# A change to a kernel

A Trainium2 kernel in Tile for eight cores. Each change is traced through the code before it is run; then its result is given, and at the end why.

## The inputs

From the reference program:

~~~python
kernel_name = 'mk_adaln_d1_jaxref_r4_8c4886'
_drawn_inputs = setup_float32
def setup_float32(seed: int=0):
    np.random.seed(seed)
    _w = jnp.asarray
    def _L0_attn_setup():
        import jax, jax.numpy as jnp
        import numpy as np
        B, S, D = (4, 512, 256)
        key = jax.random.key(0)
        k1, k2 = jax.random.split(key)
        x = jax.random.normal(k1, (B, S, D), dtype=jnp.float32)
        W = jax.random.normal(k2, (2 * D, D), dtype=jnp.float32) * 0.02
        return {'x': x, 'W': W}
    _L0_attn_in = _L0_attn_setup()
    def _L0_ffn_setup():
        import jax, jax.numpy as jnp
        import numpy as np
        H = 256
        I = 128
        E = 32
        TOP_K = 6
        N_GROUP = 8
        TOPK_GROUP = 4
        SCALE = 2.5
        N_SHARED = 2
        SI = I * N_SHARED
        B, S = (2, 256)
        key = jax.random.key(0)
        ks = jax.random.split(key, 8)
        x = jax.random.normal(ks[0], (B, S, H), jnp.float32)
        gate_weight = jax.random.normal(ks[1], (E, H), jnp.float32) * 0.02
        e_score_correction_bias = jax.random.normal(ks[2], (E,), jnp.float32) * 0.01
        experts_gate_up = jax.random.normal(ks[3], (E, 2 * I, H), jnp.float32) * 0.02
        experts_down = jax.random.normal(ks[4], (E, H, I), jnp.float32) * 0.02
        shared_gate_w = jax.random.normal(ks[5], (SI, H), jnp.float32) * 0.02
        shared_up_w = jax.random.normal(ks[6], (SI, H), jnp.float32) * 0.02
        shared_down_w = jax.random.normal(ks[7], (H, SI), jnp.float32) * 0.02
        return {'x': x, 'gate_weight': gate_weight, 'e_score_correction_bias': e_score_correction_bias, 'experts_gate_up': experts_gate_up, 'experts_down': experts_down, 'shared_gate_w': shared_gate_w, 'shared_up_w': shared_up_w, 'shared_down_w': shared_down_w}
    _L0_ffn_in = _L0_ffn_setup()
    _L0_c = _w((lambda *s: np.random.randn(*s).astype(np.float32) * 0.05)(8, 256))
    _L0_wmod = _w((lambda *s: np.random.randn(*s).astype(np.float32) * 0.05)(256, 6 * 256) * 256 ** (-0.5))
    _d = {'L0_attn_x': _L0_attn_in['x'], 'L0_attn_W': _L0_attn_in['W'], 'L0_ffn_gate_weight': _L0_ffn_in['gate_weight'], 'L0_ffn_e_score_correction_bias': _L0_ffn_in['e_score_correction_bias'], 'L0_ffn_experts_gate_up': _L0_ffn_in['experts_gate_up'], 'L0_ffn_experts_down': _L0_ffn_in['experts_down'], 'L0_ffn_shared_gate_w': _L0_ffn_in['shared_gate_w'], 'L0_ffn_shared_up_w': _L0_ffn_in['shared_up_w'], 'L0_ffn_shared_down_w': _L0_ffn_in['shared_down_w'], 'L0_c': _L0_c, 'L0_wmod': _L0_wmod}
    _x0 = _d['L0_attn_x']
    _d['L0_attn_x'] = jax.random.normal(jax.random.fold_in(jax.random.key(0), 1), (8, 512, 256), dtype=_x0.dtype)
    del _x0
    return _d
def setup_float32(seed=0):
    import zlib
    import numpy as np
    out = dict(_drawn_inputs(seed))
    spreads = {}
    factors = {'L0_ffn_gate_weight': 8.0,
     'L0_ffn_e_score_correction_bias': 8.0,
     'L0_ffn_experts_gate_up': 8.0,
     'L0_ffn_experts_down': 8.0,
     'L0_ffn_shared_gate_w': 8.0,
     'L0_ffn_shared_up_w': 8.0,
     'L0_ffn_shared_down_w': 8.0}
    for name, (base, spread) in spreads.items():
        noise = np.random.default_rng([zlib.crc32(name.encode()), seed]).standard_normal(out[name].shape)
        drawn = base * np.exp(spread * noise) if base else spread * noise
        out[name] = jnp.asarray(drawn.astype(out[name].dtype))
    for name, factor in factors.items():
        out[name] = (out[name] * factor).astype(out[name].dtype)
    return out
def setup_inputs():
    return {k: jnp.asarray(v).astype(jnp.bfloat16) for k, v in setup_float32(0).items()}
~~~

## The kernel

This version passes the check below.

~~~python
import contextlib
from concourse import mybir
import concourse.bass as bass
from concourse.masks import make_identity
ACT = mybir.ActivationFunctionType
OP = mybir.AluOpType
AX = mybir.AxisListType
bf = mybir.dt.bfloat16
f32 = mybir.dt.float32
hf = mybir.dt.float16
P = 128
D = 256
E = 32
NT = 4
EC = 8
TICK0 = 8600 % 3413
WARM = 160
POOL_UNITS = (1, 3, 5, 7, 9)
XN = hf
NUDGE = {
    190: 0.5, 207: -4, 230: -4, 235: -4, 268: -40, 282: 2, 286: 20, 293: 4, 340: 40, 344: 40, 722: 2, 734: 1, 744:
    -2, 749: -1, 754: -1, 764: 2, 774: -2, 779: -2,
}
SLACK = 350
FILLER = 1000
HOP = 200
class Ps:
    def __init__(self, pool, shape, dt, tag):
        self.args, self.tag, self.opened, self.t = (pool, shape, dt), tag, False, None
    def __call__(self):
        if self.t is None:
            pool, shape, dt = self.args
            self.t = pool.tile(shape, dt, name=self.tag, tag=self.tag)
        return self.t
class Op:
    def __init__(self, eng, dur, fn, prio, lat):
        self.eng, self.dur, self.fn, self.rank, self.prio, self.lat = eng, dur, fn, prio, prio, lat
        self.users, self.opens, self.ps = [], [], set()
class Plan:
    def __init__(self, slots):
        self.ops, self.writer, self.readers, self.slots = [], {}, {}, dict(slots)
    def op(self, eng, dur, fn, r=(), w=(), prio=0, lat=HOP):
        o = Op(eng, dur, fn, prio, lat)
        deps = set()
        for k in r:
            deps.add(self.writer[k])
            if isinstance(k, Ps):
                deps.update(x for x in self.readers.get(k, ()) if x.eng != eng)
        for k in w:
            if k in self.writer:
                deps.add(self.writer[k])
            deps.update(self.readers.get(k, ()))
        for k in r:
            self.readers.setdefault(k, []).append(o)
        for k in w:
            self.writer[k], self.readers[k] = o, []
        for k in (*r, *w):
            if isinstance(k, Ps) and k not in o.ps:
                o.ps.add(k)
                if not k.opened:
                    k.opened = True
                    o.opens.append(k)
        deps.discard(o)
        o.deps = deps
        for d in deps:
            d.users.append(o)
        o.idx = len(self.ops)
        o.prio += NUDGE.get(o.idx, 0)
        self.ops.append(o)
        return o
    def simulate(self, ops, reserved):
        ids = set(map(id, ops))
        left = {id(o): sum(id(d) in ids for d in o.deps) for o in ops}
        at = {id(o): 0 for o in ops}
        ps_left = {}
        for o in ops:
            for k in o.ps:
                ps_left[k] = ps_left.get(k, 0) + 1
        slots, free, freeing, started, log = dict(self.slots), {}, [], set(), []
        ready = [o for o in ops if not left[id(o)]]
        moe, t, cols = False, 0, {}
        def pe_rate(t):
            k = (t + TICK0) // 3413
            if cols.get(k - 1, 0) < 3060:
                return 0.833
            return 0.417 if cols.get(k - 2, 0) < 3060 else 0.513
        def duration(o):
            return o.dur * pe_rate(t) if o.eng == "PE" else o.dur
        def in_the_way(o):
            end = t + duration(o)
            for s, p in reserved.get(o.eng, ()):
                if t < s < end - SLACK and id(p) not in started and p is not o and p.prio < o.prio:
                    return s
            for p in ready:
                if p.eng == o.eng and p.prio < min(o.prio, 10) and t < at[id(p)] < end - SLACK:
                    return at[id(p)]
            return None
        while len(log) < len(ops):
            for f in [f for f in freeing if f[0] <= t]:
                freeing.remove(f)
                slots[f[1]] += 1
            nxt, best = [f[0] for f in freeing], None
            for o in sorted(ready, key=lambda o: (at[id(o)] if o.eng == "DMA" else o.prio, o.idx)):
                when = max(at[id(o)], free.get(o.eng, 0))
                if when > t:
                    nxt.append(when)
                    continue
                if any(slots[k.tag] < 1 for k in o.opens):
                    continue
                s = in_the_way(o)
                if s is not None:
                    nxt.append(s)
                    continue
                best = o
                break
            if best is None:
                t = min(x for x in nxt if x > t)
                continue
            o = best
            ready.remove(o)
            if o.rank >= FILLER and moe:
                log.append((t, None))
                for u in o.users:
                    left[id(u)] -= 1
                    if not left[id(u)]:
                        ready.append(u)
                continue
            moe = moe or 100 <= o.rank < FILLER
            started.add(id(o))
            for k in o.opens:
                slots[k.tag] -= 1
            dur = duration(o)
            if o.eng == "PE":
                k = int((t + TICK0) // 3413)
                cols[k] = cols.get(k, 0) + o.dur
            end = t + dur
            log.append((t, o))
            free[o.eng] = end
            for u in o.users:
                if id(u) not in ids:
                    continue
                at[id(u)] = max(at[id(u)], end if u.eng == o.eng == "PE" else end + o.lat)
                left[id(u)] -= 1
                if not left[id(u)]:
                    ready.append(u)
            for k in o.ps:
                ps_left[k] -= 1
                if not ps_left[k]:
                    freeing.append((end + HOP, k.tag))
        return log
    def run(self, urgent):
        need, todo = set(), [o for o in self.ops if o.rank < urgent]
        while todo:
            o = todo.pop()
            if o not in need:
                need.add(o)
                todo.extend(o.deps)
        reserved = {}
        for t, o in self.simulate([o for o in self.ops if o in need], {}):
            if o and o.rank < urgent:
                reserved.setdefault(o.eng, []).append((t, o))
        for t, o in self.simulate(self.ops, reserved):
            if o and o.fn:
                o.fn()
def input_shard_spec():
    a = ("core_a", "core_b", "hbm")
    return {"L0_attn_x": (a, None, None), "L0_c": (a, None)}
def kernel(tc, ins, outs):
    nc = tc.nc
    x = ins["L0_attn_x"][:]
    W = ins["L0_attn_W"][:]
    gw = ins["L0_ffn_gate_weight"][:]
    eb = ins["L0_ffn_e_score_correction_bias"][:]
    gu = ins["L0_ffn_experts_gate_up"][:].flatten_outer_dims()
    dn = ins["L0_ffn_experts_down"][:].flatten_outer_dims()
    sg = ins["L0_ffn_shared_gate_w"][:]
    su = ins["L0_ffn_shared_up_w"][:]
    sd = ins["L0_ffn_shared_down_w"][:]
    cvec = ins["L0_c"][:]
    wmod = ins["L0_wmod"][:]
    out = outs[0]
    EN = mybir.EngineType
    V, S, G, T = nc.vector, nc.scalar, nc.gpsimd, nc.tensor
    with (
        tc.sbuf_pool(name="cst", bufs=1) as cst,
        tc.sbuf_pool(name="wrk", bufs=2) as wrk,
        tc.psum_pool(name="ps", bufs=6) as pp,
        tc.psum_pool(name="pacc", bufs=2) as pacc,
        tc.tile_pool(name="dram", bufs=1, space=bass.MemoryType.DRAM) as dpool,
        tc.manual_schedule(engines={EN.PE, EN.Activation, EN.DVE, EN.Pool, EN.SP}),
    ):
        plan = Plan({"ps": 6, "acc": 1})
        op = plan.op
        def pst(shape, dt=f32):
            return Ps(pp, shape, dt, "ps")
        def sb(shape, dt, name):
            return cst.tile(shape, dt, name=name)
        def act_t(n, scaled=False):
            return 50 + 0.84 * n + (187 if scaled else 0)
        op("wz", 500, None, w=["wz"])
        def load(key, at, o, i, tr=False):
            if tr:
                nc.sync.dma_start_transpose(out=o, in_=i)
            else:
                nc.sync.dma_start(out=o, in_=i)
            op("load " + key, at, None, w=[key], lat=0)
        xs = [sb([P, 2, D], bf, f"xs{h}") for h in range(2)]
        ccol = sb([P, 2], bf, "ccol")
        wm = [sb([P, 2, 768], bf, f"wm{h}") for h in range(2)]
        wk = sb([P, 2, D], bf, "wk")
        wvT = sb([P, 2, D], bf, "wvT")
        gwT = sb([P, 2, E], bf, "gwT")
        eb_b = sb([P, E], bf, "eb_b")
        sgT = sb([P, 2, D], bf, "sgT")
        suT = sb([P, 2, D], bf, "suT")
        sdT = sb([P, 2, D], bf, "sdT")
        guT = [sb([P, 2, EC * 256], bf, f"guT{k}") for k in range(E // EC)]
        dnT = [sb([P, 1, EC * 256], bf, f"dnT{k}") for k in range(E // EC)]
        xr = x[0].rearrange("(h t p) d -> h p t d", p=P, h=2)
        wr = wmod.rearrange("(k p) (h n) -> h p k n", p=P, h=2)
        load("xs0", 2420, xs[0][:], xr[0])
        with nc.allow_non_contiguous_dma(reason="one vector of 256"):
            load("c", 2550, ccol[:], cvec[0].rearrange("(k p) -> p k", p=P))
        load("wm0", 3970, wm[0][:], wr[0])
        load("xs1", 4360, xs[1][:], xr[1])
        load("wk", 4760, wk[:], W[0:D, :].rearrange("(k p) n -> p k n", p=P))
        load("wvT", 5700, wvT[:], W[D : 2 * D, :], True)
        load("wm1", 6370, wm[1][:], wr[1])
        load("sgT", 7300, sgT[:], sg, True)
        load("suT", 7760, suT[:], su, True)
        load("gwT", 8500, gwT[:], gw, True)
        load("eb", 9000, eb_b[:], eb.unsqueeze(0).to_broadcast([P, E]))
        def dma(eng, dur, lat, dma_dur, done, fn, key, r=(), prio=0):
            op(eng, dur, fn, r=r, w=["issue " + key], prio=prio, lat=lat)
            op("DMA", dma_dur, None, r=["issue " + key], w=[key], prio=prio, lat=done)
        def load_tr(key, o, i, cols, prio, r=()):
            d = {512: 1154, 2048: 2072, 4096: 3864}[cols]
            dma(
                "SP", d, 1182 - d, 448 * cols / 512, 950,
                lambda: nc.sync.dma_start_transpose(out=o, in_=i), key, r, prio,
            )
        op("SP", 7400, None, w=["head"], prio=-1)
        def load_gu(k, prio):
            load_tr(f"gu{k}", guT[k][:], gu[k * EC * 256 : (k + 1) * EC * 256, :], 4096, prio, ["head"])
        def load_dn(k, prio):
            load_tr(f"dn{k}", dnT[k][:], dn[k * EC * 256 : (k + 1) * EC * 256, :], 2048, prio, ["head"])
        load_gu(0, 50)
        load_gu(1, 51)
        load_tr("sdT", sdT[:], sd, 512, 52, ["head"])
        load_gu(2, 53)
        load_gu(3, 54)
        load_dn(0, 55)
        wz = sb([P, P], bf, "wz")
        V.memset(wz[:], 0.0)
        mhalf = sb([P, 4], f32, "mhalf")
        V.memset(mhalf[:], -0.5)
        eps = sb([P, 1], f32, "eps")
        V.memset(eps[:], 1e-5)
        one = sb([P, 1], f32, "one")
        V.memset(one[:], 1.0)
        dum = sb([P, 1], f32, "dum")
        V.memset(dum[:], 0.0)
        dum2 = sb([P, 1], f32, "dum2")
        S.preload_act_table_set("natural_log_exp_and_others")
        S.activation(dum2[:], dum[:], ACT.Exp)
        identf = sb([P, P], f32, "identf")
        make_identity(nc, identf[:])
        identh = sb([P, P], hf, "identh")
        V.tensor_copy(identh[:], identf[:])
        identb = sb([P, P], bf, "identb")
        V.tensor_copy(identb[:], identf[:])
        cmask = sb([P, P], bf, "cmask")
        G.memset(cmask[:], 0.0)
        G.affine_select(
            out=cmask[:], in_=cmask[:], compare_op=OP.is_ge, fill=-1e30, base=0,
            pattern=[[-1, P]], channel_multiplier=1,
        )
        zi = sb([P, E], mybir.dt.int32, "zi")
        G.iota(zi[:], pattern=[[1, E]], base=0, channel_multiplier=0)
        zt = sb([P, E], f32, "zt")
        V.tensor_scalar(zt[:], zi[:], -1e-30, None, OP.mult)
        acc_ps = [Ps(pacc, [P, 2, D], f32, "acc")] + [Ps(pacc, [P, 1, D], f32, "acc") for _ in range(2)]
        acc_ps[0]()
        warm = acc_ps[1]()
        acc_ps[1].opened = True
        for _ in range(WARM):
            op(
                "PE", P, lambda: T.matmul(warm[:, 0, 0:P], lhsT=wz[:], rhs=wz[:], start=True, stop=True),
                r=["wz"], w=["fill"], prio=FILLER,
            )
        ce = sb([P, 2], f32, "ce")
        cr = sb([P, 2], f32, "cr")
        cs = sb([P, 2], hf, "cs")
        op("ACT", 95, lambda: S.activation(ce[:], ccol[:], ACT.Exp, scale=-1.0), r=["c"], w=["ce"])
        op("DVE", 70, lambda: V.tensor_scalar(ce[:], ce[:], 1.0, None, OP.add), r=["ce"], w=["ce"])
        op("DVE", 85, lambda: V.reciprocal(cr[:], ce[:]), r=["ce"], w=["cr"])
        op("DVE", 70, lambda: V.tensor_tensor(cs[:], cr[:], ccol[:], OP.mult), r=["cr", "c"], w=["cs"])
        mod = [sb([P, 6], f32, f"mod{h}") for h in range(2)]
        c1 = [sb([P, 2], f32, f"c1{h}") for h in range(2)]
        gp = [sb([P, 2], f32, f"gp{h}") for h in range(2)]
        gn = [sb([P, 2], f32, f"gn{h}") for h in range(2)]
        gcl = sb([P, 2], f32, "gcl")
        g16 = [sb([P, 2], hf, f"g16{h}") for h in range(2)]
        grow = [sb([P, D], f32, f"grow{h}") for h in range(2)]
        def modulation(h, prio, prio2):
            mps = pst([P, 6])
            def mm():
                for m in range(6):
                    for k in range(2):
                        T.matmul(
                            mps()[:, m : m + 1], lhsT=wm[h][:, k, m * P : (m + 1) * P], rhs=cs[:, k : k + 1],
                            start=(k == 0), stop=(k == 1),
                        )
            op("PE", 390 if h == 0 else 700, mm, r=[f"wm{h}", "cs"], w=[mps], prio=prio)
            op("ACT", 60, lambda: S.copy(mod[h][:], mps()[:]), r=[mps], w=[f"mod{h}"], prio=prio)
            op(
                "ACT", 150, lambda: S.activation(c1[h][:], mps()[:, 2:4], ACT.Identity, bias=one[:]),
                r=[mps], w=[f"c1{h}"], prio=prio,
            )
            g = mod[h][:, 4:6]
            lo, hi = f"lo{h}", f"hi{h}"
            def dve(fn, r, w):
                op("DVE", 70, fn, r=r, w=[w], prio=prio2)
            dve(lambda: V.tensor_scalar(gp[h][:], g, 0.25, None, OP.max), [f"mod{h}"], hi)
            dve(lambda: V.tensor_scalar(gn[h][:], g, -0.25, None, OP.min), [f"mod{h}"], lo)
            dve(lambda: V.scalar_tensor_tensor(gp[h][:], g, 0.0, gp[h][:], OP.is_ge, OP.mult), [hi], hi)
            dve(lambda: V.scalar_tensor_tensor(gn[h][:], g, 0.0, gn[h][:], OP.is_lt, OP.mult), [lo], lo)
            dve(lambda: V.tensor_tensor(g16[h][:], gp[h][:], gn[h][:], OP.add), [lo, hi], f"g16{h}")
            if h == 0:
                dve(lambda: V.tensor_tensor(gcl[:], gp[h][:], gn[h][:], OP.add), [lo, hi], "gcl")
            rps = pst([P, D])
            def row():
                for j in range(2):
                    T.matmul(
                        rps()[:, j * P : (j + 1) * P], lhsT=g16[h][:, j : j + 1].to_broadcast([P, P]),
                        rhs=identh[:], start=True, stop=True,
                    )
            op("PE", 256, row, r=[f"g16{h}"], w=[rps], prio=prio2)
            op("ACT", 264, lambda: S.copy(grow[h][:], rps()[:]), r=[rps], w=[f"grow{h}"], prio=prio2)
        hT = [[sb([P, 2 * P], hf, f"hT{h}{j}") for j in range(2)] for h in range(2)]
        qT = [[sb([P, 2 * P], hf, f"qT{h}{j}") for j in range(2)] for h in range(2)]
        vv = [sb([P, 2, D], hf, f"vv{h}") for h in range(2)]
        res = [sb([P, 2, D], f32, f"res{h}") for h in range(2)]
        x1 = [sb([P, D], f32, f"x1{t}") for t in range(NT)]
        h2T = [sb([P, 2, 2 * P], hf, f"h2T{h}") for h in range(2)]
        dg = sb([P, 2, P], hf, "dg")
        ebf = sb([P, E], f32, "ebf")
        def stats(src, keys, tag, prio):
            n = len(src)
            mv = sb([P, n, 2], f32, "mv" + tag)
            ve = sb([P, n], f32, "ve" + tag)
            rs = sb([P, n, 1], f32, "rs" + tag)
            for i in range(n):
                st = sb([P, 6], f32, f"st{tag}{i}")
                op("DVE", 335, lambda i=i, st=st: V.bn_stats(st[:], src[i]), r=[keys[i]], w=[f"st{tag}{i}"], prio=prio)
            for i in range(n):
                st = f"st{tag}{i}"
                op(
                    "DVE", 75, lambda i=i, st=st: V.bn_aggr(mv[:, i, :], st_tiles[st][:]),
                    r=[st], w=[f"mv{tag}{i}"], prio=prio,
                )
            if tag in ("a0", "a1", "b0"):
                op(
                    "ACT", 95, lambda: S.activation(ve[:], mv[:, :, 1], ACT.Ln, bias=eps[:]),
                    r=[f"mv{tag}{i}" for i in range(n)], w=["ve" + tag], prio=prio, lat=30,
                )
                op(
                    "ACT", 95, lambda: S.activation(rs[:, :, 0], ve[:], ACT.Exp, scale=-0.5),
                    r=["ve" + tag], w=["rs" + tag], prio=prio,
                )
            else:
                op(
                    "DVE", 70, lambda: V.tensor_scalar(ve[:], mv[:, :, 1], 1e-5, None, OP.add),
                    r=[f"mv{tag}{i}" for i in range(n)], w=["ve" + tag], prio=prio,
                )
                op(
                    "POOL", 505 if n == 1 else 664, lambda: G.tensor_tensor(rs[:, :, 0], ve[:], mhalf[:, 0:n], OP.pow),
                    r=["ve" + tag], w=["rs" + tag], prio=prio,
                )
            return mv, rs
        st_tiles = {}
        _sb = sb
        def sb(shape, dt, name):
            st_tiles[name] = _sb(shape, dt, name)
            return st_tiles[name]
        def group(h, prio):
            tiles = (2 * h, 2 * h + 1)
            kx = f"xs{h}"
            mv, rs = stats([xs[h][:, i, :] for i in range(2)], [kx, kx], f"a{h}", prio)
            hT_ps = [pst([P, 2 * P], hf) for j in range(2)]
            for i in range(2):
                xh = sb([P, D], hf, f"xh{h}{i}")
                xe, xd, X = ("DVE", 256, V)
                op(
                    xe, xd,
                    lambda i=i, xh=xh, X=X: X.tensor_scalar(
                        xh[:], xs[h][:, i, :], mv[:, i, 0:1], rs[:, i, :], OP.subtract, OP.mult
                    ),
                    r=[f"rsa{h}"], w=[f"xh{h}{i}"], prio=prio,
                )
                def tr(i=i, xh=xh):
                    for j in range(2):
                        T.transpose(hT_ps[j]()[:, i * P : (i + 1) * P], xh[:, j * P : (j + 1) * P], identh[:])
                op("PE", 256, tr, r=[f"xh{h}{i}"], w=hT_ps, prio=prio)
            op(
                "ACT", 451,
                lambda: S.activation(
                    hT[h][0][:], hT_ps[0]()[:], ACT.Identity, bias=mod[0][:, 0:1], scale=c1[0][:, 0:1]
                ),
                r=[hT_ps[0], "c10"], w=[f"hT{h}0"], prio=prio,
            )
            op(
                "DVE", 319,
                lambda: V.tensor_scalar(hT[h][1][:], hT_ps[1]()[:], c1[0][:, 1:2], mod[0][:, 1:2], OP.mult, OP.add),
                r=[hT_ps[1], "c10"], w=[f"hT{h}1"], prio=prio,
            )
            hk = [f"hT{h}0", f"hT{h}1"]
            for j in range(2):
                q = pst([P, 2 * P])
                def q_mm(j=j, q=q):
                    for k in range(2):
                        T.matmul(
                            q()[:], lhsT=wk[:, k, j * P : (j + 1) * P], rhs=hT[h][k][:], start=(k == 0), stop=(k == 1)
                        )
                op("PE", 512, q_mm, r=[*hk, "wk"], w=[q], prio=prio)
                if j == 1 or h == 1:
                    op(
                        "ACT", 264, lambda j=j, q=q: S.copy(qT[h][j][:], q()[:]), r=[q], w=[f"qT{h}{j}"], prio=prio
                    )
                else:
                    op("DVE", 331, lambda q=q: V.tensor_copy(qT[h][0][:], q()[:]), r=[q], w=[f"qT{h}0"], prio=prio)
            s_ps = []
            for t in tiles:
                nk = t + 1
                s = pst([P, nk * P])
                s_ps.append(s)
                def s_mm(t=t, nk=nk, s=s):
                    T.matmul(
                        s()[:, t * P : nk * P], lhsT=identb[:], rhs=cmask[:], start=True, stop=False,
                        skip_group_check=True,
                    )
                    for k in range(2):
                        for hh in range((nk + 1) // 2):
                            w = min(2, nk - 2 * hh) * P
                            lo = 2 * hh * P
                            T.matmul(
                                s()[:, lo : lo + w], lhsT=qT[h][k][:, (t % 2) * P : (t % 2 + 1) * P],
                                rhs=hT[hh][k][:, 0:w], start=False,
                                stop=(k == 1 and hh == (nk + 1) // 2 - 1), skip_group_check=True,
                            )
                op("PE", 128 + 256 * nk, s_mm, r=["hT00", "hT01", *hk, f"qT{h}0", f"qT{h}1"], w=[s], prio=prio)
            nm = sb([P, 2], f32, f"nm{h}")
            sm = sb([P, 2], f32, f"sm{h}")
            ri = sb([P, 2], f32, f"ri{h}")
            pT = []
            for i, t in enumerate(tiles):
                nk = t + 1
                s = s_ps[i]
                op(
                    "DVE", 65 + 1.04 * nk * P,
                    lambda i=i, s=s: V.tensor_reduce(nm[:, i : i + 1], s()[:], AX.X, OP.max, negate=True),
                    r=[s], w=[f"nm{t}"], prio=prio,
                )
                pb = sb([P, nk * P], hf, f"pb{t}")
                op(
                    "ACT", 244 + 0.84 * nk * P,
                    lambda i=i, s=s, pb=pb: S.activation(
                        pb[:], s()[:], ACT.Exp, bias=nm[:, i : i + 1], accum_out=sm[:, i : i + 1]
                    ),
                    r=[s, f"nm{t}"], w=[f"pb{t}", f"sm{t}"], prio=prio,
                )
                p_ = pst([P, nk, P], hf)
                def p_tr(nk=nk, p_=p_, pb=pb):
                    for kt in range(nk):
                        T.transpose(p_()[:, kt, :], pb[:, kt * P : (kt + 1) * P], identh[:])
                op("PE", nk * P, p_tr, r=[f"pb{t}"], w=[p_], prio=prio)
                pt = sb([P, nk, P], hf, f"pT{t}")
                pT.append(pt)
                if h == 0:
                    op(
                        "DVE", 65 + 0.52 * nk * P, lambda pt=pt, p_=p_: V.tensor_copy(pt[:], p_()[:]),
                        r=[p_], w=[f"pT{t}"], prio=prio,
                    )
                else:
                    op(
                        "ACT", act_t(nk * P), lambda pt=pt, p_=p_: S.copy(pt[:], p_()[:]),
                        r=[p_], w=[f"pT{t}"], prio=prio,
                    )
                op(
                    "DVE", 75, lambda i=i: V.reciprocal(ri[:, i : i + 1], sm[:, i : i + 1]),
                    r=[f"sm{t}"], w=[f"ri{t}"], prio=prio,
                )
            v_ps = pst([P, 2, D])
            for i in range(2):
                def v_mm(i=i):
                    for k in range(2):
                        T.matmul(
                            v_ps()[:, i, :], lhsT=hT[h][k][:, i * P : (i + 1) * P], rhs=(wvg if h else wvT)[:, k, :],
                            start=(k == 0), stop=(k == 1),
                        )
                op("PE", 512, v_mm, r=[*hk, "wvg1" if h else "wvT"], w=[v_ps], prio=prio + 1)
            if h == 0:
                op(
                    "DVE", 602,
                    lambda: V.tensor_tensor(
                        vv[h][:], v_ps()[:], grow[0][:].unsqueeze(1).to_broadcast([P, 2, D]), OP.mult
                    ),
                    r=[v_ps, "grow0"], w=[f"vv{h}"], prio=prio + 1,
                )
            else:
                op("ACT", 478, lambda: S.copy(vv[h][:], v_ps()[:]), r=[v_ps], w=[f"vv{h}"], prio=prio + 1)
            r_ps = pst([P, 2, D])
            for i in range(2):
                def r_mm(i=i):
                    T.matmul(
                        r_ps()[:, i, :], lhsT=identb[:], rhs=xs[h][:, i, :], start=(i == 0), stop=False,
                        skip_group_check=True,
                    )
                    for j in range(2):
                        T.matmul(
                            r_ps()[:, i, j * P : (j + 1) * P], lhsT=hT[h][j][:, i * P : (i + 1) * P],
                            rhs=dg[:, j, :], start=False, stop=(i == 1 and j == 1), skip_group_check=True,
                        )
                op("PE", 512, r_mm, r=[*hk, kx, "dg"], w=[r_ps], prio=prio + 2)
            for i, t in enumerate(tiles):
                op(
                    "ACT", 264, lambda i=i: S.copy(res[h][:, i, :], r_ps()[:, i, :]), r=[r_ps], w=[f"res{t}"],
                    prio=prio + 2,
                )
            for i, t in enumerate(tiles):
                a = pst([P, D])
                def pv(i=i, t=t, a=a):
                    for kt in range(t + 1):
                        T.matmul(
                            a()[:], lhsT=pT[i][:, kt, :], rhs=vv[kt // 2][:, kt % 2, :], start=(kt == 0), stop=(kt == t)
                        )
                op("PE", 256 * (t + 1), pv, r=[f"pT{t}", "vv0", f"vv{h}"], w=[a], prio=prio)
                op(
                    "DVE", 396,
                    lambda i=i, t=t, a=a: V.scalar_tensor_tensor(
                        x1[t][:], a()[:], ri[:, i : i + 1], res[h][:, i, :], OP.mult, OP.add
                    ),
                    r=[a, f"ri{t}", f"res{t}"], w=[f"x1{t}"], prio=prio,
                )
            mv2, rs2 = stats([x1[t][:] for t in tiles], [f"x1{t}" for t in tiles], f"b{h}", prio)
            t_ps = [pst([P, 2 * P], XN) for j in range(2)]
            for i, t in enumerate(tiles):
                xn = sb([P, D], XN, f"xn{t}")
                op(
                    "DVE", 323,
                    lambda i=i, t=t, xn=xn: V.tensor_scalar(
                        xn[:], x1[t][:], mv2[:, i, 0:1], rs2[:, i, :], OP.subtract, OP.mult
                    ),
                    r=[f"rsb{h}"], w=[f"xn{t}"], prio=prio,
                )
                def t2(i=i, xn=xn):
                    for j in range(2):
                        T.transpose(t_ps[j]()[:, i * P : (i + 1) * P], xn[:, j * P : (j + 1) * P],
                                    identh[:] if XN == hf else identf[:])
                op("PE", 256 if XN == hf else 512, t2, r=[f"xn{t}"], w=t_ps, prio=prio)
            op(
                "ACT", 451,
                lambda: S.activation(
                    h2T[h][:, 0, :], t_ps[0]()[:], ACT.Identity, bias=mod[1][:, 0:1], scale=c1[1][:, 0:1]
                ),
                r=[t_ps[0], "c11"], w=[f"h2T{h}0"], prio=prio,
            )
            op(
                "DVE", 319 if XN == hf else 452,
                lambda: V.tensor_scalar(
                    h2T[h][:, 1, :], t_ps[1]()[:], c1[1][:, 1:2], mod[1][:, 1:2], OP.mult, OP.add
                ),
                r=[t_ps[1], "c11"], w=[f"h2T{h}1"], prio=prio,
            )
            return sm
        cbt = [[sb([P, 8, 2 * P], bf, f"cb{h}{k}") for k in range(E // 8)] for h in range(2)]
        def gate(h, prio):
            nt = 2
            n = nt * P
            l_ps = pst([P, nt, E])
            def mm():
                for i in range(nt):
                    for k in range(2):
                        T.matmul(
                            l_ps()[:, i, :], lhsT=h2T[h][:, k, i * P : (i + 1) * P], rhs=gwT[:, k, :],
                            start=(k == 0), stop=(k == 1),
                        )
            op("PE", 512, mm, r=[f"h2T{h}0", f"h2T{h}1", "gwT", "ebf"], w=[l_ps], prio=prio)
            sc = sb([P, nt, E], f32, f"sc{h}")
            sf = sb([P, nt, E], f32, f"sf{h}")
            gs = sb([P, nt, 8], f32, f"gs{h}")
            g8 = sb([P, nt, 8], f32, f"g8{h}")
            m8 = sb([P, nt, 8], f32, f"m8{h}")
            ws = sb([P, nt], f32, f"ws{h}")
            cw = sb([P, nt, E], bf, f"cw{h}")
            sf4 = sf[:].rearrange("p t (g e) -> p t g e", e=4)
            K = f"gate{h}"
            op("ACT", 104, lambda: S.activation(sc[:], l_ps()[:], ACT.Tanh, scale=0.5), r=[l_ps, "silu"], w=[K], prio=prio)
            def dve(dur, fn):
                op("DVE", dur, fn, r=[K], w=[K], prio=prio)
            dve(102, lambda: V.tensor_scalar(sc[:], sc[:], 0.5, 0.5, OP.mult, OP.add))
            dve(135, lambda: V.tensor_tensor(sf[:], sc[:], ebf[:].unsqueeze(1).to_broadcast([P, nt, E]), OP.add))
            dve(135, lambda: V.tensor_reduce(gs[:], sf4, AX.X, OP.max))
            dve(154, lambda: [V.max(g8[:, i, :], gs[:, i, :]) for i in range(nt)])
            dve(85, lambda: V.tensor_tensor(gs[:], gs[:], g8[:, :, 3:4].to_broadcast([P, nt, 8]), OP.is_ge))
            dve(
                204,
                lambda: [
                    V.tensor_tensor(
                        sf4[:, i], sf4[:, i], gs[:, i, :].unsqueeze(2).to_broadcast([P, 8, 4]), OP.mult
                    )
                    for i in range(nt)
                ],
            )
            dve(135, lambda: V.tensor_tensor(sf[:], sf[:], zt[:].unsqueeze(1).to_broadcast([P, nt, E]), OP.add))
            dve(204, lambda: [V.max(m8[:, i, :], sf[:, i, :]) for i in range(nt)])
            dve(135, lambda: V.tensor_tensor(sf[:], sf[:], m8[:, :, 5:6].to_broadcast([P, nt, E]), OP.is_ge))
            dve(135, lambda: V.tensor_tensor(sf[:], sf[:], sc[:], OP.mult))
            dve(135, lambda: V.tensor_reduce(ws[:], sf[:], AX.X, OP.add))
            dve(70, lambda: V.tensor_scalar(ws[:], ws[:], 1e-20, 0.4, OP.add, OP.mult))
            dve(81, lambda: V.reciprocal(ws[:], ws[:]))
            dve(135, lambda: V.tensor_tensor(cw[:], sf[:], ws[:].unsqueeze(2).to_broadcast([P, nt, E]), OP.mult))
            c_ps = pst([E, n], bf)
            def c_tr():
                for i in range(nt):
                    T.transpose(c_ps()[:, i * P : (i + 1) * P], cw[:, i, :], identb[:])
            op("PE", n, c_tr, r=[K], w=[c_ps], prio=prio)
            cT = sb([E, n], bf, f"cT{h}")
            op("DVE", 198, lambda: V.tensor_copy(cT[:], c_ps()[:]), r=[c_ps], w=[f"cT{h}"], prio=prio)
            cd = dpool.tile([E, n], bf, name=f"cd{h}")
            dma(
                "POOL", 505, 270, 46, 1164, lambda: G.dma_start(out=cd[:], in_=cT[:]), f"cd{h}", [f"cT{h}"], prio
            )
            for k in range(E // 8):
                dma(
                    "SP", 379, 628, 1589, 950,
                    lambda k=k: nc.sync.dma_start(
                        out=cbt[h][k][:], in_=cd[k * 8 : (k + 1) * 8, :].unsqueeze(0).to_broadcast([P, 8, n])
                    ),
                    f"cb{h}{k}", [f"cd{h}"], (56.2 + k) if h == 0 else 60 + k,
                )
        def acc(t):
            return acc_ps[0]()[:, t, :] if t < 2 else acc_ps[t - 1]()[:, 0, :]
        def acc_key(t):
            return acc_ps[max(t - 1, 0)]
        started = set()
        left = [34] * (NT - 1) + [35]
        rg = sb([P, 2], f32, "rg")
        rg16 = sb([P, 2], hf, "rg16")
        xg = sb([P, D], hf, "xg")
        def residual_in_acc(t, prio):
            rps = pst([P, D])
            op("DVE", 75, lambda: V.reciprocal(rg[:], g16[1][:]), r=["g161", "issue cd1"], w=["rg32"], prio=prio)
            op("DVE", 75, lambda: V.tensor_copy(rg16[:], rg[:]), r=["rg32"], w=["rg"], prio=prio)
            def row():
                for j in range(2):
                    T.matmul(
                        rps()[:, j * P : (j + 1) * P], lhsT=rg16[:, j : j + 1].to_broadcast([P, P]),
                        rhs=identh[:], start=True, stop=True,
                    )
            op("PE", 256, row, r=["rg"], w=[rps], prio=prio)
            op(
                "DVE", 335, lambda: V.tensor_tensor(xg[:], x1[t][:], rps()[:], OP.mult),
                r=[rps, f"x1{t}"], w=["xg"], prio=prio,
            )
            def mm():
                left[t] -= 1
                T.matmul(
                    acc(t), lhsT=identh[:], rhs=xg[:], start=t - 1 not in started, stop=left[t] == 0,
                    skip_group_check=True,
                )
                started.add(t - 1)
            op("PE", 256, mm, r=["xg"], w=[acc_key(t)], prio=prio)
        def unit(u, t0, nt, prio):
            n = nt * P
            h, off = t0 // 2, (t0 % 2) * P
            g_ps = pst([P, 2, n])
            wkey = ["sgT", "suT"] if u < 2 else [f"gu{(u - 2) // EC}"]
            tag = f"{u}_{t0}"
            def gu_mm():
                for s in range(2):
                    for k in range(2):
                        if u < 2:
                            lhsT = (sgT, suT)[s][:, k, u * P : (u + 1) * P]
                        else:
                            c0 = ((u - 2) % EC) * 256 + s * P
                            lhsT = guT[(u - 2) // EC][:, k, c0 : c0 + P]
                        T.matmul(
                            g_ps()[:, s, :], lhsT=lhsT, rhs=h2T[h][:, k, off : off + n],
                            start=(k == 0), stop=(k == 1),
                        )
            op("PE", 4 * n, gu_mm, r=[*wkey, f"h2T{h}0", f"h2T{h}1"], w=[g_ps], prio=prio)
            tl = {}
            def silu():
                tl["sl"] = wrk.tile([P, n], bf, name=f"sl{n}", bufs=8)
                S.activation(tl["sl"][:], g_ps()[:, 0, :], ACT.Silu)
            op("ACT", 50 + 0.84 * n, silu, r=[g_ps, "silu"], w=["sl" + tag], prio=prio)
            via_pool = t0 == 0 and u in POOL_UNITS
            if via_pool:
                def up():
                    tl["up"] = wrk.tile([P, n], bf, name=f"up{n}", bufs=5)
                    S.copy(tl["up"][:], g_ps()[:, 1, :])
                op("ACT", act_t(n), up, r=[g_ps], w=["up" + tag], prio=prio)
                def pool_mult():
                    tl["ab"] = wrk.tile([P, n], bf, name=f"ab{n}", bufs=48)
                    G.tensor_tensor(tl["ab"][:], tl["sl"][:], tl["up"][:], OP.mult)
                op("POOL", 580, pool_mult, r=["up" + tag, "sl" + tag], w=["ab" + tag], prio=prio)
            def mult():
                tl["ab"] = wrk.tile([P, n], bf, name=f"ab{n}", bufs=48 if n == 256 else 24)
                V.tensor_tensor(tl["ab"][:], tl["sl"][:], g_ps()[:, 1, :], OP.mult)
            if not via_pool:
                op("DVE", 68 + 1.04 * n, mult, r=[g_ps, "sl" + tag], w=["ab" + tag], prio=prio)
            e = u - 2
            if u >= 2:
                pool = n == P and u % 2 == 0
                op(
                    "POOL" if pool else "DVE", 340 if pool else 69 + 0.52 * n,
                    lambda: (G if pool else V).tensor_tensor(
                        tl["ab"][:], tl["ab"][:], cbt[h][e // 8][:, e % 8, off : off + n], OP.mult
                    ),
                    r=["ab" + tag, f"cb{h}{e // 8}"], w=["ab" + tag], prio=prio + 2,
                )
            keys = {acc_key(t0 + i) for i in range(nt)}
            def down():
                rhs = sdT[:, u, :] if u < 2 else dnT[e // EC][:, 0, (e % EC) * 256 : (e % EC + 1) * 256]
                for i in range(nt):
                    t = t0 + i
                    bank = max(t - 1, 0)
                    left[t] -= 1
                    T.matmul(
                        acc(t), lhsT=tl["ab"][:, i * P : (i + 1) * P], rhs=rhs,
                        start=bank not in started, stop=left[t] == 0, skip_group_check=True,
                    )
                    started.add(bank)
            op(
                "PE", 256 * nt, down, r=["ab" + tag, "sdT" if u < 2 else f"dn{e // EC}"], w=list(keys), prio=prio + 4
            )
        every = {0: [sb([P, 8, 2, D], bf, "every0")], 2: [sb([P, 8, D], bf, "every2")]}
        every[3] = [sb([P, 8, D], bf, f"every3{k}") for k in range(2)]
        handle = []
        def open_exchange(shared):
            stack = contextlib.ExitStack()
            cc = stack.enter_context(
                tc.collective(
                    replica_groups=[list(range(8))], shared_outs=[e[:] for e in shared], sems=len(shared)
                )
            )
            handle[:] = [stack, cc]
        def send(k, dst, src):
            pat = "R p f -> S p R f" if len(src.shape) == 2 else "R p t d -> S p R t d"
            handle[1].remote_dma_broadcast_einops(dst, src, remote_sem=handle[1].sems[k], repeat=pat)
        def receive(k, dst):
            handle[1].wait_inc(handle[1].sems[k], 16, acquire=[dst[:]])
        def store(t, src):
            nc.sync.dma_start(out=out[:, t * P : (t + 1) * P, :].rearrange("b p d -> p b d"), in_=src)
        def finish(t0, nt, prio):
            ob = sb([P, nt, D] if nt > 1 else [P, D], bf, f"ob{t0}")
            for i in range(nt):
                t = t0 + i
                of = sb([P, D], f32, f"of{t}")
                op(
                    "DVE", 335, lambda t=t, of=of: V.tensor_tensor(of[:], acc(t), grow[1][:], OP.mult),
                    r=[acc_key(t), "grow1"], w=[f"of{t}"], prio=prio,
                )
                o = ob[:, i, :] if nt > 1 else ob[:]
                op(
                    "DVE", 335, lambda t=t, of=of, o=o: V.tensor_tensor(o, of[:], x1[t][:], OP.add),
                    r=[f"of{t}"], w=[f"ob{t}"], prio=prio,
                )
            def exchange():
                e = every[t0][0]
                open_exchange([e] if t0 == 0 else [e, *every[NT - 1]])
                send(0, e[:], ob[:])
                receive(0, e)
                if t0 == 0:
                    handle[0].close()
                for i in range(nt):
                    store(t0 + i, e[:, :, i, :] if nt > 1 else e[:])
            op("POOL", 100, exchange, r=[f"ob{t0 + i}" for i in range(nt)], w=[f"every{t0}"], prio=prio)
        def finish_last(prio):
            t = NT - 1
            half = [slice(0, P // 2), slice(P // 2, P)]
            ob = sb([P, D], bf, f"ob{t}")
            op(
                "DVE", 335, lambda: V.tensor_tensor(ob[:], acc(t), grow[1][:], OP.mult),
                r=[acc_key(t), "grow1"], w=[f"ob{t}"], prio=prio,
            )
            def exchange():
                for k, p in enumerate(half):
                    send(1 + k, every[t][k][p], ob[p])
                for k, p in enumerate(half):
                    receive(1 + k, every[t][k])
                handle[0].close()
                for k, p in enumerate(half):
                    r0 = t * P + k * (P // 2)
                    nc.sync.dma_start(
                        out=out[:, r0 : r0 + P // 2, :].rearrange("b p d -> p b d"), in_=every[t][k][p]
                    )
            op("POOL", 100, exchange, r=[f"ob{t}", "every2"], w=["end"], prio=prio)
        modulation(0, 0, 2)
        for j in range(2):
            op(
                "POOL", 620,
                lambda j=j: G.tensor_scalar(dg[:, j, :], identh[:], gcl[:, j : j + 1], None, OP.mult),
                r=["gcl"], w=["dg" if j else "dg0"], prio=3,
            )
        modulation(1, 12, 40)
        wvg = sb([P, 2, D], hf, "wvg")
        for k in range(2):
            op(
                "POOL", 640, lambda k=k: G.tensor_tensor(wvg[:, k, :], wvT[:, k, :], grow[0][:], OP.mult),
                r=["wvT", "grow0", "wvg0"][: 2 + k], w=[f"wvg{k}"], prio=11,
            )
        group(0, 0)
        sm = group(1, 10)
        op("POOL", 150, lambda: G.tensor_copy(ebf[:], eb_b[:]), r=["eb"], w=["ebf"], prio=20)
        op("ACT", 1380, lambda: S.activation(dum2[:], sm[:, 1:2], ACT.Silu), r=["sm2", "sm3"], w=["silu"], prio=5)
        gate(0, 20)
        for k in range(1, 4):
            load_tr(f"dn{k}", dnT[k][:], dn[k * EC * 256 : (k + 1) * EC * 256, :], 2048, 56.5 + k, ["cd0"])
        gate(1, 22)
        jobs = [(u, 0, 2) for u in range(34)] + [(u, 2, 2) for u in range(2, 20)]
        jobs += [(u, t, 1) for t in (2, 3) for u in (*range(20, 34), 0, 1)]
        for i, (u, t0, nt) in enumerate(jobs):
            unit(u, t0, nt, 100 + i)
            if i == 40:
                residual_in_acc(NT - 1, 100 + i)
            if i in (33, 67):
                finish(*((0, 2) if i == 33 else (2, 1)), 90)
        finish_last(90)
        plan.run(5)
~~~

## The check

Each version is built for the chip and then run in the instruction-level simulator with its race detector on. The run must end, and the outputs must be finite and agree with the reference within bounds. A version can fail by a data race, a semaphore race, a deadlock, NaN or inf, wrong values, a read of memory that it has not written, or a refusal by the build. The simulator fills memory that was never written with NaN and refuses most reads of bytes that still belong to an earlier tile. Tile gives a tile its slot at its first write; tiles of one tag take their slots in the order in which the code first writes them, while other ready work may be reordered; a deadlock over slots is found when the kernel is built.

## Change 1, to the kernel above

~~~diff
--- before.py
+++ after.py
@@ -18,8 +18,8 @@
 POOL_UNITS = (1, 3, 5, 7, 9)
 XN = hf
 NUDGE = {
-    190: 0.5, 207: -4, 230: -4, 235: -4, 268: -40, 282: 2, 286: 20, 293: 4, 340: 40, 344: 40, 722: 2, 734: 1, 744:
-    -2, 749: -1, 754: -1, 764: 2, 774: -2, 779: -2,
+    19: -4, 193: 12, 197: 40, 200: 40, 204: -2, 230: 4, 231: 8, 234: 2, 236: 12, 246: -2, 247: -40, 282: 40, 289:
+    -1, 310: 40, 338: -20, 710: 1, 738: 2, 768: 2, 778: -0.5, 783: 2, 793: -1,
 }
 SLACK = 350
 FILLER = 1000
@@ -777,6 +777,8 @@
                 for i in range(nt):
                     store(t0 + i, e[:, :, i, :] if nt > 1 else e[:])
             op("POOL", 100, exchange, r=[f"ob{t0 + i}" for i in range(nt)], w=[f"every{t0}"], prio=prio)
+            op("DMA", 1456 * nt, None, r=[f"every{t0}"], w=[f"got{t0}"], prio=prio, lat=1350)
+            op("DMA", 1556 * nt, None, r=[f"got{t0}"], w=[f"stored{t0}"], prio=prio)
         def finish_last(prio):
             t = NT - 1
             half = [slice(0, P // 2), slice(P // 2, P)]
@@ -796,7 +798,11 @@
                     nc.sync.dma_start(
                         out=out[:, r0 : r0 + P // 2, :].rearrange("b p d -> p b d"), in_=every[t][k][p]
                     )
-            op("POOL", 100, exchange, r=[f"ob{t}", "every2"], w=["end"], prio=prio)
+            op("POOL", 100, exchange, r=[f"ob{t}", "every2"], w=["sent"], prio=prio)
+            for k in range(2):
+                op("DMA", 728, None, r=["sent"], w=[f"got{t}{k}"], prio=prio, lat=1560)
+            for k in range(2):
+                op("DMA", 780, None, r=[f"got{t}{k}"], w=[f"stored{t}{k}"], prio=prio)
         modulation(0, 0, 2)
         for j in range(2):
             op(
~~~

### Trace

1. Hunks in order.
 - `NUDGE` is replaced. It is added to `o.prio` by op index, so it alters the order in which `simulate` logs ops and `run` calls `fn`.
 - `finish` gains two `op("DMA", ...)` with `fn` None and keys `got{t0}`, `stored{t0}`.
 - `finish_last` renames `end` to `sent` and adds four such ops. No buffer, bank, semaphore or shape is touched.

2. New names. `got0`, `got2`, `got30`, `got31` are each written before they are read, and `every{t0}` is written by the op just above. Nothing reads `end`. `if o and o.fn` skips None, so these ops issue nothing. They close.

3. Indices by hand.
 - wz 0, loads 1-11, head 12, then pairs gu0 13/14, gu1 15/16, sdT 17/18, gu2 19/20, gu3 21/22, dn0 23/24.
 - 160 fillers take 25-184; ce..cs take 185-188.
 - modulation(0): mm 189, mod0 190, c10 191, hi 192, lo 193, hi 194, lo 195, g16 196, gcl 197, row 198, grow0 199.
 - dg 200 and 201; modulation(1) 202-211; wvg 212-213; group(0) from 214.
 - In group(0): s_mm 230/231, p_tr 234, ri0 236, v_mm 242/243, r_mm 245/246, res0 247.

4. Index 19 at -4: gu2 is issued at 49, ahead of gu0 at 50. Each `load_tr` has its own tile and key, and consumers read that key. Harmless.

5. Index 204 at -2: c11 (10) precedes mod1 (12) on ACT. The h2T ops read `mod[1]` but list only `c11`. Could they be logged before mod1? mod1 is ready together with c11, lasts 60, and `end - SLACK` never blocks it. Group 0's h2T comes only after all of its attention, so ACT gaps should admit mod1 first.

6. Indices 197 and 200, both +40. gcl becomes 42; the j=0 dg op becomes 43, while j=1 stays at 3. Their keys are `w=["dg" if j else "dg0"]`, both with `r=["gcl"]`. The j=1 op does not depend on j=0, and `r_mm` lists only `r=[*hk, kx, "dg"]`. Before, equal priorities and idx put j=0 first. Now Pool takes j=1 first, and r_mm becomes eligible without j=0. Yet r_mm reads `rhs=dg[:, j, :]` for j=0 too. Does j=0 still start first?

7. After j=1 ends at time e, r_mm is ready at e+200. The j=0 op starts at e unless wvg0 (prio 11, 640 long) is ready by then. That depends on gcl's delay.
 - DVE approximately: lo0 at prio 14 falls behind bn_stats of xs1, hT1 and aggr, about 5776; second lo 6046; g16 and gcl ready 6316.
 - qT0 holds DVE about 6190-6521; g16 runs 6521-6591; both xh1 ops (prio 10) run to about 7103; gcl then runs, and j=1 on Pool is about 7373-7993.
 - grow0: row from 6791, ACT copy from about 7100, so wvg0 is ready near 7564 (wvT arrived at 5700).
 - At 7993 Pool takes wvg0 (11) before j=0 (43), which starts near 8633.

8. r_mm then. Index 246 is at -2 and 230/231 are at +4/+8, so r_mm 245 (prio 2) outranks s_mm on PE. It is ready near 8193, some 440 before j=0 starts. PSUM slots near 8193: s0, s1, v_ps and two hT_ps of group 1 make five of six, so r_ps can plausibly open. `log` is in start order, so r_mm's `fn` is called before the j=0 `tensor_scalar`.

9. Consequence. Tile derives order from the instructions as traced; a matmul traced before the write gets no wait on it. `dg[:, 0, :]` has no other writer, and `cst` places it once. The matmul reads unwritten bytes, NaN in the simulator.

10. Remaining nudges. 193, 234, 236 and 247 move ops whose keys are complete (`lo0`, `p_`, `ri0`, `res0`). For slots, `opens` and `freeing` give out a PSUM slot only after every earlier user has been logged, so emitted order makes no PSUM slot cycle. `started` and `left` follow call order, and downs on one `acc_key` chain through `writer`. Later indices move ops of group 1 and the units; the keys examined there (`wvg1` through `wvg0`, the gate's `K`, `ab`) carry their dependencies.

11. Weighing. The added DMA ops only model time. The one dangerous place is the inverted dg pair, whose missing `dg0` dependency is exposed by 200:+40, worsened by 197:+40 and by the earlier r_mm. The timing is a hand estimate with a window of about 440, so a pass remains possible if j=0 or a PSUM slot falls otherwise. The forecast is a read of never-written `dg`.

Verdict before the run: it reads memory that it has not written, or goes out of bounds (chance of passing: 30 in 100).

### Result

The version read memory that it had not written, or went out of bounds.

~~~text
concourse.bass_interp.WorkerFailure: Worker process crashed during simulation: 1 (exit code 1), 2 (exit code 1), 3 (exit code 1), 4 (exit code 1), 5 (exit code 1), 6 (exit code 1), 7 (exit code 1), 8 (exit code 1)
Worker 1 raised RuntimeError: Attempt to read data for sbuf tensor dg_208 (id: 72) accessed memory that's uninitialized
(The other workers' errors are in this exception's `raised`, and on stderr.)
~~~

## Trying a fix

Steps 6 to 9 found this fault: `dg_208` is the tile `dg`, traced as read by `r_mm` before index 200, raised by 40, wrote `dg[:, 0, :]`. A repair must make `r_mm` wait for `dg0` too. The slip of step 5, `mod` read under the `c1` keys alone, is mended likewise.

~~~diff
--- before.py
+++ after.py
@@ -408,10 +408,10 @@
                     hT[h][0][:], hT_ps[0]()[:], ACT.Identity, bias=mod[0][:, 0:1], scale=c1[0][:, 0:1]
                 ),
-                r=[hT_ps[0], "c10"], w=[f"hT{h}0"], prio=prio,
+                r=[hT_ps[0], "c10", "mod0"], w=[f"hT{h}0"], prio=prio,
             )
             op(
                 "DVE", 319,
                 lambda: V.tensor_scalar(hT[h][1][:], hT_ps[1]()[:], c1[0][:, 1:2], mod[0][:, 1:2], OP.mult, OP.add),
-                r=[hT_ps[1], "c10"], w=[f"hT{h}1"], prio=prio,
+                r=[hT_ps[1], "c10", "mod0"], w=[f"hT{h}1"], prio=prio,
             )
             hk = [f"hT{h}0", f"hT{h}1"]
@@ -522,5 +522,5 @@
                             rhs=dg[:, j, :], start=False, stop=(i == 1 and j == 1), skip_group_check=True,
                         )
-                op("PE", 512, r_mm, r=[*hk, kx, "dg"], w=[r_ps], prio=prio + 2)
+                op("PE", 512, r_mm, r=[*hk, kx, "dg0", "dg"], w=[r_ps], prio=prio + 2)
             for i, t in enumerate(tiles):
                 op(
@@ -564,5 +564,5 @@
                     h2T[h][:, 0, :], t_ps[0]()[:], ACT.Identity, bias=mod[1][:, 0:1], scale=c1[1][:, 0:1]
                 ),
-                r=[t_ps[0], "c11"], w=[f"h2T{h}0"], prio=prio,
+                r=[t_ps[0], "c11", "mod1"], w=[f"h2T{h}0"], prio=prio,
             )
             op(
@@ -571,5 +571,5 @@
                     h2T[h][:, 1, :], t_ps[1]()[:], c1[1][:, 1:2], mod[1][:, 1:2], OP.mult, OP.add
                 ),
-                r=[t_ps[1], "c11"], w=[f"h2T{h}1"], prio=prio,
+                r=[t_ps[1], "c11", "mod1"], w=[f"h2T{h}1"], prio=prio,
             )
             return sm
~~~

Both Pool writes of `dg`, and the copy into `mod`, are now logged before their readers, whatever the nudges. No op is added, so every index in `NUDGE` keeps its meaning. The later `r_mm` shifts the rest of the order. At most four `pv` banks wait for `res`, which leaves two of six for `r_ps`, so a slot deadlock is unlikely. A second missing key, exposed by that shift, is the remaining risk. Chance of passing: 83 in 100.

The patched version passed the check.

The run confirms that the patched version passes; it was not run on a chip. `"dg0"` on `r_mm` cures the fault and adds no order that its reads do not need, and every nudge stays. The `"mod0"` and `"mod1"` hunks name true reads, but no run tested them alone. Another place to mend: no key orders the `t0 == 2` exchange after the `t0 == 0` one, although both use `handle`; the single `acc` slot puts only `of0` and `of1` before it.

## Why change 1 failed

For the order to hold whatever the nudges, every op that reads a tile filled in parts has to depend on the writer of each part that it reads, either by listing that part's key or through a listed key whose op depends on it, as `wvg1` depends on `wvg0`. `r_mm` reads `dg[:, j, :]` for both j, yet `dg0` had a writer and no reader. Before the change both Pool ops had prio 3, and the tie on `o.idx` alone put j=0 first.

By the code a chip would be harmed too (not run): the matmul would take whatever SBUF held and put it into `res`.

The trace in hindsight. The forecast was right, and by the real cause. Step 6 decided it. The index count in step 3 stands when recounted. Step 10 is slightly wrong: it gives the later indices to group 1 and the units, but index 338 is the SP load of `cb00` in `gate(0)`. That load reads `cd0` and its readers list `cb00`, so the move is harmless and the forecast does not turn on it.

Steps 7 and 8 rest on hand-estimated times, a guess: the message confirms that some `r_mm` came before a write of `dg`, but not 7993, 8633 or the window of 440. Step 5's worry over the h2T ops before mod1 was settled neither by the message nor by the pass, since the patched version lists `"mod1"` and so rules that order out.

To carry over. When priorities in a hand-made schedule change, check that every op reading a tile filled in parts depends, directly or through another key, on the writer of each part that it reads, since an equal-priority tie may have been the only order.
